# A change to a kernel

A Trainium2 kernel in raw Bass. Each change is traced through the code before it is run; then its result is given, and at the end why.

## The inputs

From the reference program:

~~~python
kernel_name = 'mk_adaln_d1_jaxref_r8_19a4df'
~~~

The reference program's inputs, by name, type and shape:

~~~text
L0_attn_x: float32 [16, 256, 128]
L0_attn_Wq: float32 [128, 128]
L0_attn_Wk: float32 [128, 128]
L0_attn_Wv: float32 [128, 128]
L0_attn_Wo: float32 [128, 128]
L0_ffn_gate_w: float32 [8, 128]
L0_ffn_we_gate: float32 [8, 128, 128]
L0_ffn_we_up: float32 [8, 128, 128]
L0_ffn_we_down: float32 [8, 128, 128]
L0_ffn_ws_gate: float32 [256, 128]
L0_ffn_ws_up: float32 [256, 128]
L0_ffn_ws_down: float32 [128, 256]
L0_c: float32 [16, 128]
L0_wmod: float32 [128, 768]
~~~

## The kernel

This version passes the check below. Parts that the changes do not touch are left out, as marked.

~~~python
from contextlib import ExitStack
import numpy as np
import concourse.bass as bass
from concourse import mybir
F32 = mybir.dt.float32
F32R = mybir.dt.float32r
BF16 = mybir.dt.bfloat16
ALU = mybir.AluOpType
ACT = mybir.ActivationFunctionType
AX_X = mybir.AxisListType.X
P = 128
B, S, D = 16, 256, 128
NT = S // P
H, DK = 16, 8
NA, NG = 4, 4
E, I = 8, 128
NSH = 2
NX = NSH + E
CAP = -(-5 * B * S * 2 // (4 * E))
W = 32
KS = 3 * NG * DK
KM = KS + 2 * NG
NR = 12
NU = 6
NP = 5
NL = 2
NQ = 3
NV = 4
T = 2 * NT
G = B // 2
N = T * P
NH = 4
EPS = 1e-5
NEG = -1e30
SCALE = float(DK) ** -0.5
EULER = 2.718281828459045
ATTENTION_PERIOD, FEED_PERIOD = 16.0, 23.6
ONCE = {
# ... lines 39 to 52 left out
ATTENTION = {
# ... lines 54 to 69 left out
    "pool": """
        rstd 0.00, add 22.38, lo 26.16, late_pool.2 63.19, late_pool.3 63.51, mask.0 66.77, mask.1 69.53,
        mask.2 70.64, mask.3 72.62, mask.4 74.75, mask.5 75.20, x1 95.74""",
    "sp": """
        put 0.00, get_q 0.74, get_k 3.23, get_late 20.93, m_put 25.10""",
}
FEED = {
    "pe": """
        x2_turn 276.66, logits 280.20, counts 290.81, comb_turn 295.93, gu.0 303.78, gu.1 303.91,
        gu.2 308.70, gu.3 311.03, down.0 312.14, down.1 313.07, gu.4 313.46, down.2 314.14, gu.5 314.50,
        gu.6 317.18, down.3 318.00, gu.7 320.87, gu.8 322.31, down.4 322.85, gu.9 323.76, down.5 326.18,
        down.6 327.02, down.7 327.13, down.8 327.77, down.9 332.21, y_turn 340.99""",
    "act": """
        h2 277.02, h2hi 287.89, silu.0 304.82, silu.1 305.25, silu.2 307.37, silu.3 312.57, silu.4 314.50,
        silu.5 315.37, silu.6 315.64, silu.7 318.62, silu.8 319.85, silu.9 325.36, y_copy 333.93""",
    "dve": """
        stats2 285.93, norm2 292.66, route.0 298.98, route.1 304.76, route.2 313.53, comb_copy 316.52,
        h2lo 319.84, hid.0 324.82, hid.1 325.87, hid.2 330.48, hid.3 333.34, hid.4 336.73, hid.5 337.48,
        hid.6 339.02, hid.7 339.75, hid.8 342.36, hid.9 345.99, final 364.86""",
    "pool": """
        rstd2 279.46, rexp 296.07, cum 300.32, weigh.2 323.26, weigh.3 324.08, weigh.4 325.87,
        weigh.5 327.79, weigh.6 328.09, weigh.7 336.61, weigh.8 336.99, weigh.9 337.55""",
    "sp": """
        comb_put 283.84, spread 290.92, store 331.81""",
}
def stages_of(engine):
    due = []
    for plan, period, count in ((ONCE, 0.0, 1), (ATTENTION, ATTENTION_PERIOD, B), (FEED, FEED_PERIOD, G)):
        for entry in filter(None, plan.get(engine, "").split(",")):
            stage, time = entry.split()
            due += [(float(time) + period * n, stage, n) for n in range(count)]
    return [(stage, n) for _, stage, n in sorted(due)]
def run(engine, stages, early=()):
    for stage, n in stages_of(engine):
        name, _, k = stage.partition(".")
        if (name, n) in early:
            continue
        if k:
            stages[name](n, int(k))
        else:
            stages[name](n)
def max_round(r):
    return (r // 3, 2 * (r % 3), 2) if r % 3 < 2 else (r // 3, 0, NG)
def exp_round(r):
    return r // 2, range(2 * (r % 2), 2 * (r % 2) + 2)
def block_kernel(nc, x, wqkv, wo, gate_w, wgu, wd, c, wmod, rope, out):
    gate_rows = nc.dram_tensor("gate_rows", [B, D], F32, kind="Internal").ap()
    qk_rows = nc.dram_tensor("qk_rows", [B, P, 4, S], F32, kind="Internal").ap()
    comb_rows = nc.dram_tensor("comb_rows", [G, T * E * P], F32, kind="Internal").ap()
    with ExitStack() as ctx:
        def sb(name, shape, dt=F32):
            return ctx.enter_context(nc.sbuf_tensor(name, shape, dt))
        def ps(name):
            return ctx.enter_context(nc.psum_tensor(name, [P, 512], F32))
        def sem(name):
            return ctx.enter_context(nc.semaphore(name))
        ps_s = [ps(f"ps_s{n}") for n in range(4)]
        ps_a, ps_b, ps_t, ps_o = ps("ps_a"), ps("ps_b"), ps("ps_t"), ps("ps_o")
        wqkv_sb = sb("wqkv_sb", [P, 3 * D])
        wturn_sb = sb("wturn_sb", [P, 2 * D])
        wqk_hi = sb("wqk_hi", [P, 2, 2 * D], F32R)
        wqk_lo = sb("wqk_lo", [P, 2, 2 * D], F32R)
        wo_sb = sb("wo_sb", [P, D])
        gw_sb = sb("gw_sb", [P, E])
        wgu_hi = sb("wgu_hi", [P, NX * 2 * I], F32R)
        wgu_lo = sb("wgu_lo", [P, NX * 2 * I], F32R)
        wd_sb = sb("wd_sb", [P, NX * D])
        wmod_sb = sb("wmod_sb", [P, 6 * D])
        rope_sb = sb("rope_sb", [P, NT, 2, DK])
        rope_tab = sb("rope_tab", [P, 2, S])
        ident = sb("ident", [P, P])
        ident_b = sb("ident_b", [P, P], BF16)
        mask_q = sb("mask_q", [P, NA, P], BF16)
# ... lines 143 to 152 left out
        gb = sb("gb", [P, B])
        x_all = sb("x_all", [P, B * NT, D])
        gates_ends = sb("gates_ends", [P, B // 2, D])
        gates_mid = sb("gates_mid", [P, B // 2, D], F32R)
# ... lines 157 to 217 left out
        hid = halves(flat_v[(B - 4) % NV]) + halves(flat_v[(B - 3) % NV])
        gy = flat_v[(B - 2) % NV][:, 0:N]
# ... lines 220 to 265 left out
        comb_turned, comb_copied, comb_stored = sem("comb_turned"), sem("comb_copied"), sem("comb_stored")
        comb_spread = [sem(f"comb_spread{p}") for p in range(NQ)]
        gate_ready, up_ready, silu_done, hid_ready, hid_weighed, down_done = (
            sem("gate_ready"), sem("up_ready"), sem("silu_done"), sem("hid_ready"), sem("hid_weighed"),
            sem("down_done"))
        y_copied, y_turned, out_ready, out_stored = (
            sem("y_copied"), sem("y_turned"), sem("out_ready"), sem("out_stored"))
        def comb_all(i):
            return k_apart[(i + B - NQ) % NQ]
        RANKS, COMBS = 10, 7
        PARTS = NX * 2 * I // N
# ... lines 277 to 279 left out
        def _(sp):
            sp.dma_start(c_sb, c).then_inc(c_loaded, 16)
            sp.dma_start(x_all[:, 0:NT, :], x[0].rearrange("(t p) d -> p t d", p=P)).then_inc(x_first, 16)
            sp.dma_start(wmod_sb[:, :], wmod).then_inc(wmod_loaded, 16)
            for dst, src in ((wqkv_sb[:, :], wqkv),
                             (rope_sb[:, :, :, :], rope.rearrange("(t p) a d -> p t a d", p=P))):
                sp.dma_start(dst, src).then_inc(qkv_loaded, 16)
            for dst, src in ((wo_sb[:, :], wo), (gw_sb[:, :], gate_w)):
                sp.dma_start(dst, src).then_inc(weights_loaded, 16)
            tiles = x.rearrange("b (t p) d -> p (b t) d", p=P)
            sp.dma_start(x_all[:, NT:4 * NT, :], tiles[:, NT:4 * NT, :]).then_inc(x_early, 16)
            sp.dma_start(x_all[:, 4 * NT:, :], tiles[:, 4 * NT:, :]).then_inc(x_rest, 16)
            def put_gates(_):
                sp.wait_ge(gates_computed, 1)
                sp.dma_start(gate_rows, gate_mag).then_inc(gates_written, 16)
            def put_ones(_, n):
                sp.wait_ge(ones_made, 1)
                sp.wait_ge(k_clear[n], 1)
                sp.dma_start(k_apart[n][KS:KM, :, :, :].rearrange("r a g q -> r a (g q)").bitcast(F32),
                             max_ones.unsqueeze(1).to_broadcast([2 * NG, NA, NG * S])).then_inc(ones_put[n], 16)
            def load_gates(_):
                sp.wait_ge(gates_written, 16)
                for dst, first in ((gates_ends[:, 0:B // 4, :], 0), (gates_mid[:, :, :].bitcast(F32), B // 4),
                                   (gates_ends[:, B // 4:, :], 3 * B // 4)):
                    rows = gate_rows[first:first + dst.shape[1]].rearrange("b d -> (b d)")
                    sp.dma_start(dst.rearrange("p b d -> p (b d)"), rows.unsqueeze(0).to_broadcast([P, rows.shape[0]])
                                 ).then_inc(gates_loaded, 16)
            def put(b):
                for s, made, stored in ((0, hi_done, hi_stored), (1, lo_done, lo_stored)):
                    sp.wait_ge(made, b + 1)
                    sp.dma_start(qk_rows[b, :, 2 * s:2 * s + 2, :], hilo[:, s, :, :].bitcast(F32)).then_inc(stored, 16)
            def rows_of(b, lo, j):
                return qk_rows[b].rearrange("(a r) (s j) q -> r a s j q", a=NA, s=2)[:, :, lo, j, :]
            def get_q(b):
                if b >= NQ:
                    sp.wait_ge(exp_scores, NR * (b - NQ + 1))
                if b == 0:
                    return
                for slot, lo in enumerate((0, 0, 1)):
                    if slot % 2 == 0:
                        sp.wait_ge(lo_stored if lo else hi_stored, 16 * (b + 1))
                    sp.dma_start(q_all[b % NQ][W * slot:W * slot + W, :, :].bitcast(F32), rows_of(b, lo, 0)
                                 ).then_inc(q_loaded[b % NQ], 16)
            def get_k(b):
                if b < NQ:
                    sp.wait_ge(k_clear[b], 1)
                else:
                    sp.wait_ge(exp_scores, NR * (b - NQ + 1))
                for slot, lo in enumerate((0, 1, 0) if b else (0, 1)):
                    sp.wait_ge(lo_stored if lo else hi_stored, 16 * (b + 1))
                    for g in range(NG):
                        at = W * slot + DK * g
                        sp.dma_start(k_apart[b % NQ][at:at + DK, :, g, :].bitcast(F32),
                                     rows_of(b, lo, 1)[DK * g:DK * g + DK]).then_inc(k_loaded[b % NQ], 16)
            def m_put(b):
                sp.wait_ge(max_copied, b + 1)
                for a in range(NA):
                    sp.dma_start(q_all[b % NQ][KS:KM, a, :].bitcast(F32), mT[2 * NG * a:2 * NG * (a + 1), :]
                                 ).then_inc(max_put, 16)
            def get_late(b):
                sp.wait_ge(hi_stored, 16 * (b + 1))
                sp.wait_ge(lo_stored, 16 * (b + 1))
                if b < NQ:
                    sp.wait_ge(late_clear[b], 1)
                else:
                    sp.wait_ge(exp_scores, NR * (b - NQ + 1))
                for slot, lo in enumerate((0, 1, 0)):
                    sp.dma_start(k_late[b % NQ][W * slot:W * slot + W, :, :].bitcast(F32), rows_of(b, lo, 1)[:, :, P:S]
                                 ).then_inc(late_loaded[b % NQ], 16)
            def comb_put(i):
                sp.wait_ge(comb_copied, i + 1)
                sp.dma_start(comb_rows[i].rearrange("(r p) -> r p", p=P), combT[:, :]).then_inc(comb_stored, 16)
            def spread(i):
                sp.wait_ge(comb_stored, 16 * (i + 1))
                if i < NQ:
                    sp.wait_ge(exp_scores, NR * (B - NQ + i + 1))
                else:
                    sp.wait_ge(hid_weighed, E * (i - NQ + 1))
                sp.dma_start(comb_all(i)[:, :, :, :].rearrange("p a g q -> p (a g q)").bitcast(F32),
                             comb_rows[i].unsqueeze(0).to_broadcast([P, T * E * P])
                             ).then_inc(comb_spread[i % NQ], 16)
            def store(i):
                sp.wait_ge(out_ready, i + 1)
                sp.dma_start(out.rearrange("b (t p) d -> p (b t) d", p=P)[:, T * i:T * i + T, :],
                             x_all[:, T * i:T * i + T, :]).then_inc(out_stored, 16)
            run("sp", {"put_ones": put_ones, "put_gates": put_gates, "load_gates": load_gates, "put": put, "get_q": get_q, "get_k": get_k, "get_late": get_late, "m_put": m_put,
                       "comb_put": comb_put, "spread": spread, "store": store})
            sp.wait_ge(out_stored, 16 * G)
        @block.gpsimd
        def _(pool):
            g = nc.gpsimd
            n = 0
            def link(ins):
                nonlocal n
                n += 1
                ins.then_inc(setup_pool, 1)
                pool.wait_ge(setup_pool, n)
            def variance_power(b, mv, ve, rstd, ready, added, done):
                pool.wait_ge(ready, b + 1)
                g.tensor_scalar(ve[:, :], mv[:, :, 1], EPS, None, ALU.add).then_inc(added, 1)
                pool.wait_ge(added, b + 1)
                g.tensor_tensor(rstd[:, :], ve[:, :], minus_half[:, 0:ve.shape[1]], ALU.pow).then_inc(done, 1)
            def rstd_of(b):
                if b > 0:
                    pool.wait_ge(xn1_ready, NT * b)
                variance_power(b, mv1, ve1, rstd1, ln1_mv, ln1_var, ln1_rstd)
            link(g.memset(ident[:, :], 0.0))
            link(g.affine_select(out=ident[:, :], in_=ident[:, :], compare_op=ALU.not_equal, fill=1.0,
                                 base=0, pattern=[[-1, P]], channel_multiplier=1))
            g.tensor_copy(ident_b[:, :], ident[:, :]).then_inc(ident_ready, 1)
            link(g.memset(minus_half[:, :], -0.5))
            rstd_of(0)
            def mask_rows(_):
                link(g.memset(mask_q[:, :, :], 0.0))
                g.affine_select(out=mask_q[:, :, :], in_=mask_q[:, :, :], compare_op=ALU.is_ge, fill=NEG, base=0,
                                pattern=[[0, NA], [-1, P]], channel_multiplier=1).then_inc(mask_ready, 1)
            def clear_late(_):
                for n in range(NQ):
                    g.memset(k_late[n][:, :, :].bitcast(F32), 1.0).then_inc(late_clear[n], 1)
            def own_rows(_):
# ... lines 400 to 406 left out
                for n, whole in ((1, own_parts[:, 0, :]), (2, own_parts[:, 0, :]), (3, own[:, :])):
                    ins = g.tensor_tensor(whole, own_parts[:, 0, :], own_parts[:, n, :], ALU.add)
                    if n < 3:
                        link(ins)
                ins.then_inc(own_made, 1)
            def late_by_pool(b, g2):
                pool.wait_ge(max_put, 16 * NA * (b + 1))
                pool.wait_ge(q_loaded[b % NQ], 16 * 3 * (b // NQ + 1))
                if b == 0:
                    pool.wait_ge(own_made, 1)
                if b >= NL:
                    pool.wait_ge(exp_scores, NR * (b - NL + 1))
                g.tensor_scalar(q_late[b % NL][0:KM, :, g2, :], q_all[b % NQ][0:KM, :, P:S].bitcast(F32),
                                own[0:KM, g2:g2 + 1], None, ALU.mult).then_inc(late_odd, 1)
            def ones_v(_, n):
                pool.wait_ge(v_clear[n], 1)
                pair = v_ones[n][:, :, :, :].rearrange("p t (c o) w -> p t c o w", o=2)
                for o in range(2):
                    for t in range(NT):
                        g.memset(pair[:, t, :, o, 16 * o + DK:16 * o + 2 * DK], 1.0).then_inc(v_ready_ones[n], 1)
            def ones_rows(_):
                ones = max_ones.rearrange("r (g q) -> r g q", g=NG)
                link(g.memset(ones, 1.0))
                link(g.affine_select(out=ones, in_=ones, compare_op=ALU.is_ge, fill=0.0,
                                     base=0, pattern=[[-2, NG], [0, S]], channel_multiplier=1))
                g.affine_select(out=ones, in_=ones, compare_op=ALU.is_ge, fill=0.0,
                                base=1, pattern=[[2, NG], [0, S]], channel_multiplier=-1).then_inc(ones_made, 1)
            def feed_constants(_):
                link(g.memset(before_b[:, :], 1.0))
                g.affine_select(out=before_b[:, :], in_=before_b[:, :], compare_op=ALU.is_gt, fill=0.0, base=0,
                                pattern=[[1, P]], channel_multiplier=-1).then_inc(route_consts, 1)
                g.memset(ones_b[:, :], 1.0).then_inc(route_consts, 1)
                link(g.memset(past[:, :, :], 0.0))
                link(g.memset(euler[:, :, :], EULER))
                for e in range(E):
                    g.memset(favour[:, e:e + 1], float(E - e)).then_inc(route_consts, 1)
            def add(b):
                pool.wait_ge(roped, 2 * (b + 1))
                if b > 0:
                    pool.wait_ge(hi_done, b)
                    pool.wait_ge(lo_done, b)
                g.tensor_tensor(qk[:, :, :], turned[:, :, 0, :], turned[:, :, 1, :], ALU.add).then_inc(qk_added, 1)
            def lo(b):
                pool.wait_ge(hi_done, b + 1)
                if b > 0:
                    pool.wait_ge(lo_stored, 16 * b)
                g.tensor_tensor(hilo[:, 1, :, :], qk[:, :, :], hilo[:, 0, :, :].bitcast(F32),
                                ALU.subtract).then_inc(lo_done, 1)
            def mask(b, u):
                v = (probs[u][:, :].rearrange("p (a q) -> p a q", a=NA)[:, :, 0:P] if u < NG else
                     probs[u][:, :].rearrange("p (a q) -> p a q", q=P))
                pool.wait_ge(exp_done, NR * b + 2 * u + 2)
                g.affine_select(out=v, in_=v, compare_op=ALU.is_ge, fill=0.0, base=0,
                                pattern=[[0, NA if u < NG else 2 * NA], [1, P]],
                                channel_multiplier=-1).then_inc(exp_masked, 1)
            def x1(b):
                pool.wait_ge(gated_ready, b + 1)
                tiles = x_all[:, NT * b:NT * b + NT, :]
                g.tensor_tensor(tiles, gated[:, :, :], tiles, ALU.add).then_inc(x1_ready, 1)
            def w_low(_, part):
                pool.wait_ge(w_hi_done, part + 1)
                g.tensor_tensor(wgu_lo[:, columns(part)], h2T,
                                wgu_hi[:, columns(part)].bitcast(F32), ALU.subtract).then_inc(w_lo_done, 1)
            def rstd2_of(i):
                if i > 0:
                    pool.wait_ge(xn2_ready, T * i)
                variance_power(i, mv2, ve2, rstd2, ln2_mv, ln2_var, ln2_rstd)
            def rexp(i):
                pool.wait_ge(ldif_done, i + 1)
                if i > 0:
                    pool.wait_ge(comb_steps, COMBS * i)
                g.tensor_tensor(ex[:, :, :], euler[:, :, :], ldif[:, :, :], ALU.pow).then_inc(route_exp, 1)
# ... lines 479 to 488 left out
            def weigh(i, k):
                if k == NSH:
                    pool.wait_ge(comb_spread[i % NQ], 16 * (i // NQ + 1))
                pool.wait_ge(hid_ready, NX * i + k + 1)
                h = hid[(NX * i + k) % NH].rearrange("i (t p) -> i t p", t=T)
                w = comb_all(i)[:, :, :, :].rearrange("i a g q -> i (a g q)").bitcast(F32)
                g.tensor_tensor(h, h, w.rearrange("i (t e p) -> i e t p", t=T, e=E)[:, k - NSH],
                                ALU.mult).then_inc(hid_weighed, 1)
# ... lines 497 to 501 left out
        def _(act):
# ... lines 503 to 506 left out
            def clear_k(_, n):
                s.activation(k_apart[n][:, :, :, :].rearrange("p a g q -> p (a g) q"),
                             zeros.unsqueeze(1).to_broadcast([P, NA * NG, S]), ACT.Copy).then_inc(k_clear[n], 1)
            def clear_v(_, n):
                s.activation(v_ones[n][:, :, :, :].rearrange("p t (c h) w -> p (t c) (h w)", h=DK),
                             zeros.unsqueeze(1).to_broadcast([P, NT * H // DK, S]), ACT.Copy).then_inc(v_clear[n], 1)
            clear_k(0, 0)
            act.wait_ge(qkv_loaded, 16 * 2)
            s.activation(wqk_hi[:, 0, :], wqkv_sb[:, 0:2 * D], ACT.Copy).then_inc(wqk_hi_done, 1)
            act.wait_ge(wturn_ready, 2)
            s.activation(wqk_hi[:, 1, :], wturn_sb[:, :], ACT.Copy).then_inc(wqk_hi_done, 1)
            def modulated(dst, src, b, which):
                return s.activation(dst, src, ACT.Identity, scale=mod[:, b, which:which + 1],
                                    bias=mod[:, b, which + 1:which + 2])
            def h1(b):
                if b == 0:
                    act.wait_ge(mod_stored, 1)
                else:
                    act.wait_ge(v_ready, b)
                    act.wait_ge(h1_lo_done, b)
                act.wait_ge(xT1_ready, b + 1)
                modulated(h1T[:, :], ps_a[:, 0:S], b, 0).then_inc(h1_copied, 1)
            def h1_high(b):
                act.wait_ge(h1_copied, b + 1)
                if b > 0:
                    act.wait_ge(qk_ready, 2 * b)
                s.activation(h1_hi[:, :], h1T[:, :], ACT.Copy).then_inc(h1_hi_done, 1)
            def v_copy(b):
                act.wait_ge(v_ready, b + 1)
# ... lines 536 to 543 left out
            def hi(b):
                act.wait_ge(qk_added, b + 1)
                if b > 0:
                    act.wait_ge(hi_stored, 16 * b)
                s.activation(hilo[:, 0, :, :], qk[:, :, :], ACT.Copy).then_inc(hi_done, 1)
            def get_first(_):
                rows = qk_rows[0].rearrange("(a r) (s j) q -> r a s j q", a=NA, s=2)
# ... lines 551 to 554 left out
                for g in range(NG):
                    at = 2 * W + DK * g
                    s.dma_start(k_apart[0][at:at + DK, :, g, :].bitcast(F32), rows[DK * g:DK * g + DK, :, 0, 1, :]
                                ).then_inc(k_loaded[0], 16)
            def m_copy(b):
                act.wait_ge(max_turned, b + 1)
                if b > 0:
                    act.wait_ge(max_put, 16 * NA * b)
                s.activation(mT[:, :], ps_t[0:2 * H, 0:S], ACT.Copy).then_inc(max_copied, 1)
            def exp(b, r):
                u, half = r // 2, r % 2
                act.wait_ge(exp_scores, NR * b + r + 1)
                if b > 0 and half == 0:
                    act.wait_ge(pv_done, NP * (b - 1) + min(u, NP - 1) + 1)
                elif half == 0 and u == NU - 1:
                    for n in range(NQ):
                        act.wait_ge(ones_put[n], 16)
                s.activation(probs[u][:, 512 * half:512 * half + 512], ps_s[2 + r % 2][:, :], ACT.Exp,
                             scale=SCALE).then_inc(exp_done, 1)
            def late_by_act(b, g):
                act.wait_ge(max_put, 16 * NA * (b + 1))
                act.wait_ge(q_loaded[b % NQ], 16 * 3 * (b // NQ + 1))
                if b == 0:
                    act.wait_ge(own_made, 1)
                if b >= NL:
                    act.wait_ge(exp_scores, NR * (b - NL + 1))
                s.activation(q_late[b % NL][0:KM, :, g, :], q_all[b % NQ][0:KM, :, P:S].bitcast(F32), ACT.Copy,
                             scale=own[0:KM, g:g + 1]).then_inc(late_even, 1)
            def o_copy(b):
                act.wait_ge(pv_done, NP * (b + 1))
                if b > 0:
                    act.wait_ge(o_turned, b)
                s.activation(oT[:, :, :].rearrange("p j q -> p (j q)"), ps_o[:, :], ACT.Copy).then_inc(o_copied, 1)
            def on_copy(b):
                act.wait_ge(on_turned, b + 1)
                if b > 0:
                    act.wait_ge(wo_ready, b)
                s.activation(onT[:, :], ps_t[:, 0:S], ACT.Copy).then_inc(on_copied, 1)
            def load_down(_):
                s.dma_start(wd_sb[:, :], wd).then_inc(ffn_loaded, 16)
            def w_load(_, part):
                if part:
                    act.wait_ge(w_lo_done, part)
                else:
                    act.wait_ge(mod_ready, 1)
                s.dma_start(h2T, wgu[:, columns(part)]).then_inc(w_loaded, 16)
            def w_high(_, part):
                act.wait_ge(w_loaded, 16 * (part + 1))
                s.activation(wgu_hi[:, columns(part)], h2T, ACT.Copy).then_inc(w_hi_done, 1)
            def h2(i):
                act.wait_ge(xT2_ready, i + 1)
                if i > 0:
                    act.wait_ge(h2_lo_done, i)
                    act.wait_ge(logits_ready, i)
                else:
                    act.wait_ge(w_lo_done, PARTS)
                for j in range(2):
                    modulated(h2T[:, S * j:S * j + S], ps_a[:, S * j:S * j + S], 2 * i + j, 2
                              ).then_inc(h2_copied, 1)
            def h2_high(i):
                act.wait_ge(h2_copied, 2 * (i + 1))
                if i >= 2:
                    act.wait_ge(up_ready, NX * (i - 1))
                elif i == 1:
                    act.wait_ge(gated_ready, 3 * B // 4)
                else:
                    act.wait_ge(hi_stored, 16 * B)
                    act.wait_ge(lo_stored, 16 * B)
                s.activation(h2_hi[i % 2][:, :], h2T[:, :], ACT.Copy).then_inc(h2_hi_done, 1)
            def silu_of(i, k):
                act.wait_ge(gate_ready, NX * i + k + 1)
                if NX * i + k >= 2:
                    act.wait_ge(hid_ready, NX * i + k - 1)
                else:
                    act.wait_ge(qk_added, B)
                s.activation(silu[k % 2], ps_s[2 * (k % 2)][:, :], ACT.Silu).then_inc(silu_done, 1)
            def y_copy(i):
                act.wait_ge(down_done, NX * (i + 1))
                if i > 0:
                    act.wait_ge(y_turned, i)
                else:
                    act.wait_ge(pv_done, NP * (B - 1))
                    act.wait_ge(gb_computed, 1)
                for j in range(2):
                    s.activation(gy[:, S * j:S * j + S], ps_b[:, S * j:S * j + S], ACT.Copy,
                                 scale=gb[:, 2 * i + j:2 * i + j + 1]).then_inc(y_copied, 1)
            run("act", {"clear_k": clear_k, "clear_v": clear_v, "load_down": load_down, "get_first": get_first, "w_load": w_load, "w_high": w_high, "h1": h1, "h1_high": h1_high, "v_copy": v_copy, "hi": hi, "m_copy": m_copy, "aexp": exp, "late_act": late_by_act, "o_copy": o_copy,
                        "on_copy": on_copy, "h2": h2, "h2hi": h2_high, "silu": silu_of, "y_copy": y_copy})
        @block.vector
        def _(dve):
            v = nc.vector
            n = 0
            def link(ins):
                nonlocal n
                n += 1
                ins.then_inc(setup_dve, 1)
                dve.wait_ge(setup_dve, n)
            def layer_stats(b, count, first, st, mv, stats, done):
                for t in range(count):
                    v.bn_stats(st[:, t, :], x_all[:, first + t, :]).then_inc(stats, 1)
                dve.wait_ge(stats, count * (b + 1))
                for t in range(count):
                    ins = v.bn_aggr(mv[:, t, :], st[:, t, :])
                ins.then_inc(done, 1)
            def normalised(count, first, mv, rstd, dst, done):
                for t in range(count):
                    v.tensor_scalar(dst[:, t, :], x_all[:, first + t, :], mv[:, t, 0:1], rstd[:, t:t + 1],
                                    ALU.subtract, ALU.mult).then_inc(done, 1)
            def stats(b):
                if b == 0:
                    dve.wait_ge(x_first, 16)
                else:
                    dve.wait_ge(x_early if b < 4 else x_rest, 16)
                    dve.wait_ge(xn1_ready, NT * b)
                    dve.wait_ge(ln1_rstd, b)
                layer_stats(b, NT, NT * b, st1, mv1, ln1_stats, ln1_mv)
            def norm(b):
                dve.wait_ge(ln1_rstd, b + 1)
                if b > 0:
                    dve.wait_ge(xT1_ready, b)
                normalised(NT, NT * b, mv1, rstd1, xn1, xn1_ready)
            def magnitude(raw, minus, sign, out_, done):
                link(v.tensor_scalar(sign, raw, 0.0, 2.0, ALU.is_ge, ALU.mult))
                link(v.tensor_scalar(minus, raw, -1.0, None, ALU.mult))
                link(v.tensor_tensor(raw, minus, raw, ALU.max))
                link(v.tensor_scalar(raw, raw, 0.25, None, ALU.max))
                v.scalar_tensor_tensor(out_, sign, -1.0, raw, ALU.add, ALU.mult).then_inc(done, 1)
            v.memset(zeros, 0.0).then_inc(zeros_made, 1)
            dve.wait_ge(c_tanh, 1)
            link(v.tensor_scalar(c_th, c_th, 1.0, 0.5, ALU.add, ALU.mult))
            v.tensor_tensor(c_silu, c_th, c_sb, ALU.mult).then_inc(c_done, 1)
            stats(0)
            dve.wait_ge(cT_ready, 1)
            v.tensor_copy(cT[:, :], ps_o[:, 0:B]).then_inc(cT_copied, 1)
            norm(0)
            dve.wait_ge(qkv_loaded, 16 * 2)
# ... lines 691 to 698 left out
            dve.wait_ge(mod_ready, 1)
            mv = ps_o[:, 0:4 * B].rearrange("p (k b) -> p b k", b=B)
            for k in range(4):
                v.tensor_scalar(mod[:, :, k], mv[:, :, k], 1.0 if k % 2 == 0 else 0.0, None, ALU.add
                                ).then_inc(setup_dve, 1)
            n += 4
            dve.wait_ge(setup_dve, n)
            v.tensor_copy(gb_raw[:, :], ps_o[:, 4 * B:5 * B]).then_inc(mod_stored, 1)
            dve.wait_ge(rope_turned, 1)
            v.tensor_copy(rope_tab[:, :, :].rearrange("p j q -> p (j q)"), ps_t[:, :]).then_inc(rope_ready, 1)
            v.tensor_copy(gate_raw, ps_o[0:B, P:P + D]).then_inc(mod_stored, 1)
            for j, raw in enumerate((wqkv_sb[:, 0:2 * D], wturn_sb[:, :])):
                dve.wait_ge(wqk_hi_done, j + 1)
                v.tensor_tensor(wqk_lo[:, j, :], raw, wqk_hi[:, j, :].bitcast(F32), ALU.subtract
                                ).then_inc(wqk_lo_done, 1)
            dve.wait_ge(rope_ready, 1)
            def h1_low(b):
                dve.wait_ge(h1_hi_done, b + 1)
                if b > 0:
                    dve.wait_ge(qk_ready, 2 * b)
                v.tensor_tensor(h1_lo[:, :], h1T[:, :], h1_hi[:, :].bitcast(F32), ALU.subtract).then_inc(h1_lo_done, 1)
            def gate_sizes(_):
                dve.wait_ge(mod_stored, 2)
                magnitude(gate_raw, gate_neg, gate_sign, gate_mag, gates_computed)
                magnitude(gb_raw[:, :], gb_neg[:, :], gb_sign[:, :], gb[:, :], gb_computed)
            def rope_turn(b, j):
                bank = (ps_b, ps_a)[j]
                dve.wait_ge(qk_ready, 2 * b + j + 1)
                if b > 0:
                    dve.wait_ge(qk_added, b)
                else:
                    dve.wait_ge(rope_turned, 1)
                v.tensor_tensor(turned[:, j, :, :], bank[:, :].rearrange("p (o q) -> p o q", o=2), rope_tab[:, :, :],
                                ALU.mult).then_inc(roped, 1)
            def row_max(b, r):
                a, head, heads = max_round(r)
                dve.wait_ge(max_scores, NR * b + r + 1)
                if b > 0 and r == 0:
                    dve.wait_ge(max_lo, b)
                v.reduce_max(mx[:, 1 if heads == 2 else 0, NG * a + head:NG * a + head + heads],
                             ps_s[r % 2][:, :].rearrange("p (g q) -> p g q", g=heads), AX_X).then_inc(max_taken, 1)
            def neg(b):
                if b > 0:
                    dve.wait_ge(max_turned, b)
                dve.wait_ge(max_taken, NR * (b + 1))
                v.tensor_scalar(neg_mx[:, :, :, 0], mx[:, :, :], -1.0, None, ALU.mult).then_inc(max_hi, 1)
                dve.wait_ge(max_hi, b + 1)
                v.scalar_tensor_tensor(neg_mx[:, :, :, 1], mx[:, :, :], -1.0, neg_mx[:, :, :, 0].bitcast(F32),
                                       ALU.mult, ALU.subtract).then_inc(max_lo, 1)
            def onorm(b):
                dve.wait_ge(o_turned, b + 1)
                if b > 0:
                    dve.wait_ge(on_turned, b)
                o = ps_t[:, :].rearrange("p (c w) -> p c w", w=2 * DK)
                v.reciprocal(rden[:, :], o[:, :, DK]).then_inc(den_rec, 1)
                dve.wait_ge(den_rec, b + 1)
                v.tensor_tensor(on[:, :, :], o[:, :, 0:DK], rden[:, :].unsqueeze(2).to_broadcast([P, NT * H, DK]),
                                ALU.mult).then_inc(on_ready, 1)
            def gate_of(b):
                if B // 4 <= b < 3 * B // 4:
                    return gates_mid[:, b - B // 4, :].bitcast(F32)
                return gates_ends[:, b if b < B // 4 else b - B // 2, :]
# ... lines 761 to 769 left out
            def stats2(i):
                dve.wait_ge(x1_ready, 2 * i + 2)
                if i > 0:
                    dve.wait_ge(xn2_ready, T * i)
                    dve.wait_ge(ln2_rstd, i)
                layer_stats(i, T, T * i, st2, mv2, ln2_stats, ln2_mv)
            def norm2(i):
                dve.wait_ge(ln2_rstd, i + 1)
                if i > 0:
                    dve.wait_ge(xT2_ready, i)
                else:
                    dve.wait_ge(w_lo_done, PARTS)
                normalised(T, T * i, mv2, rstd2, xn2, xn2_ready)
            def route(i, k):
                (route_logits, route_ranks, route_weights)[k](i)
            wide = lambda t: t[:, :].unsqueeze(2).to_broadcast([P, T, E])
            def route_logits(i):
                dve.wait_ge(logits_ready, i + 1)
                if i > 0:
                    dve.wait_ge(route_exp, i)
                lg = ps_a[:, 0:T * E].rearrange("p (t e) -> p t e", t=T)
                v.reduce_max(lmax[:, :], lg, AX_X).then_inc(lmax_done, 1)
                dve.wait_ge(lmax_done, i + 1)
                v.tensor_tensor(ldif[:, :, :], lg, wide(lmax), ALU.subtract).then_inc(ldif_done, 1)
            def route_ranks(i):
                step = RANKS * i
                def then(ins):
                    nonlocal step
                    step += 1
                    ins.then_inc(rank_steps, 1)
                    dve.wait_ge(rank_steps, step)
# ... lines 801 to 808 left out
                then(v.tensor_tensor(sel1[:, :, :], key1[:, :, :], wide(top1), ALU.is_equal))
                then(v.scalar_tensor_tensor(rest[:, :, :], sel1[:, :, :], 3 * NEG, ldif[:, :, :], ALU.mult, ALU.add))
                then(v.reduce_max(rmax[:, :], rest[:, :, :], AX_X))
                then(v.tensor_tensor(ge2[:, :, :], rest[:, :, :], wide(rmax), ALU.is_ge))
                then(v.tensor_tensor(key2[:, :, :], ge2[:, :, :], fav, ALU.mult))
                then(v.reduce_max(top2[:, :], key2[:, :, :], AX_X))
                then(v.tensor_tensor(sel2[:, :, :], key2[:, :, :], wide(top2), ALU.is_equal))
                then(v.tensor_tensor(sel[:, :, :], sel1[:, :, :], sel2[:, :, :], ALU.add))
                v.tensor_tensor(sel_b[:, :, :], sel1[:, :, :], sel2[:, :, :], ALU.add).then_inc(sel_ready, 1)
            def route_weights(i):
                step = COMBS * i
# ... lines 820 to 825 left out
                dve.wait_ge(comb_steps, step + 3)
                v.scalar_tensor_tensor(wden[:, :], esum[:, :], 1e-20, wsum[:, :], ALU.mult, ALU.add
                                       ).then_inc(comb_steps, 1)
                dve.wait_ge(comb_steps, step + 4)
                v.reciprocal(wrec[:, :], wden[:, :]).then_inc(comb_steps, 1)
                dve.wait_ge(counts_ready, i + 1)
                pos = ps_a[:, T * E:2 * T * E].rearrange("p (t e) -> p t e", t=T)
                v.scalar_tensor_tensor(ekeep[:, :, :], pos, float(CAP), esel[:, :, :], ALU.is_lt, ALU.mult
                                       ).then_inc(comb_steps, 1)
                dve.wait_ge(comb_steps, step + 6)
                if i > 0:
                    dve.wait_ge(comb_turned, i)
                v.tensor_tensor(comb[:, :, :], ekeep[:, :, :], wide(wrec), ALU.mult).then_inc(comb_steps, 1)
            def comb_copy(i):
                dve.wait_ge(comb_turned, i + 1)
                if i > 0:
                    dve.wait_ge(comb_stored, 16 * i)
                v.tensor_copy(combT[:, :], ps_a[0:T * E, P:2 * P]).then_inc(comb_copied, 1)
            def h2_low(i):
                dve.wait_ge(h2_hi_done, i + 1)
                if i >= 2:
                    dve.wait_ge(up_ready, NX * (i - 1))
                v.tensor_tensor(h2_lo[i % 2][:, :], h2T[:, :], h2_hi[i % 2][:, :].bitcast(F32), ALU.subtract
                                ).then_inc(h2_lo_done, 1)
            def hidden(i, k):
                dve.wait_ge(silu_done, NX * i + k + 1)
                dve.wait_ge(up_ready, NX * i + k + 1)
                if NX * i + k >= NH:
                    dve.wait_ge(down_done, NX * i + k - NH + 1)
                else:
                    dve.wait_ge(pv_done, NP * (B - 2))
                v.tensor_tensor(hid[(NX * i + k) % NH], silu[k % 2], ps_s[2 * (k % 2) + 1][:, :],
                                ALU.mult).then_inc(hid_ready, 1)
            def final(i):
                dve.wait_ge(y_turned, i + 1)
                tiles = x_all[:, T * i:T * i + T, :]
                v.tensor_tensor(tiles, ps_t[:, :].rearrange("p (t d) -> p t d", t=T), tiles, ALU.add
                                ).then_inc(out_ready, 1)
            run("dve", {"gate_sizes": gate_sizes, "h1_low": h1_low, "stats": stats, "norm": norm, "rope": rope_turn, "dmax": row_max, "neg": neg,
                        "onorm": onorm, "gated": gated_of, "stats2": stats2, "norm2": norm2, "route": route,
                        "comb_copy": comb_copy, "h2lo": h2_low, "hid": hidden, "final": final}, {("stats", 0), ("norm", 0)})
        @block.tensor
        def _(pe):
            mm = nc.tensor.matmul
            tr = nc.tensor.transpose
            pe.wait_ge(c_done, 1)
            pe.wait_ge(ident_ready, 1)
            tr(ps_o[:, 0:B], c_silu, ident[0:B, 0:B]).then_inc(cT_ready, 1)
            def x_turn(b):
                pe.wait_ge(xn1_ready, NT * (b + 1))
                if b > 0:
                    pe.wait_ge(roped, 2 * b)
                for t in range(NT):
                    ins = tr(ps_a[:, t * P:t * P + P], xn1[:, t, :], ident[:, :])
                ins.then_inc(xT1_ready, 1)
            pe.wait_ge(cT_copied, 1)
            pe.wait_ge(wmod_loaded, 16)
            for n, j in enumerate((1, 0, 4, 3, 5)):
                ins = mm(ps_o[:, B * n:B * n + B], wmod_sb[:, D * j:D * j + D], cT[:, :], start=True, stop=True)
            mm(ps_o[0:B, P:P + D], cT[:, :], wmod_sb[:, 2 * D:3 * D], start=True, stop=True).then_inc(mod_ready, 1)
            x_turn(0)
            pe.wait_ge(rope_spread, 2 * NT)
            for j in range(2):
                for t in range(NT):
                    at = (NT * j + t) * P
                    ins = tr(ps_t[:, at:at + P], rope_rep[:, j, t, :, :].rearrange("p h d -> p (h d)"), ident[:, :])
            ins.then_inc(rope_turned, 1)
            def split_product(dst, w_hi, w_lo, x_hi, x_lo):
                mm(dst, w_hi, x_hi, start=True, stop=False)
                mm(dst, w_hi, x_lo, start=False, stop=False)
                return mm(dst, w_lo, x_hi, start=False, stop=True)
            def gu_product(bank, i, c0):
                return split_product(bank[:, :], wgu_hi[:, c0:c0 + I], wgu_lo[:, c0:c0 + I],
                                     h2_hi[i % 2][:, :], h2_lo[i % 2][:, :])
            def qk_project(b, j):
                bank = (ps_b, ps_a)[j]
                pe.wait_ge(h1_lo_done, b + 1)
                if b == 0:
# ... lines 904 to 910 left out
            def v_project(b):
                pe.wait_ge(roped, 2 * b + 1)
                for t in range(NT):
                    ins = mm(ps_b[:, t * D:t * D + D], h1T[:, t * P:t * P + P], wqkv_sb[:, 2 * D:3 * D],
                             start=True, stop=True)
                ins.then_inc(v_ready, 1)
            def keep_busy(bank, count):
                for _ in range(count):
                    mm(bank[:, :], ident_b[:, :], ident_b[:, :].unsqueeze(1).to_broadcast([P, NG, P]), start=True,
                       stop=True)
            def max_scores_of(b, r):
                a, head, heads = max_round(r)
                if b == 0:
                    if r == 0:
                        pe.wait_ge(mod_stored, 2)
                    keep_busy(ps_o, 1 if r else 12)
                elif b == 1 and r == 0:
                    keep_busy(ps_o, 5)
                t = 1 if heads == 2 else 0
                keys = S if t else P
# ... lines 931 to 937 left out
                view = ps_s[r % 2][:, :].rearrange("p (g q) -> p g q", g=heads)
                mm(view[:, :, keys - P:keys], ident_b[:, :], mask_q[:, 0:heads, :], start=True, stop=False,
                   skip_group_check=True)
                mm(view[:, :, :], q_all[b % NQ][0:KS, a, P * t:P * t + P],
                   k_apart[b % NQ][0:KS, a, head:head + heads, 0:keys], start=False, stop=True,
                   skip_group_check=True).then_inc(max_scores, 1)
            def m_turn(b):
                pe.wait_ge(max_lo, b + 1)
# ... lines 946 to 995 left out
            def o_turn(b):
# ... lines 997 to 1000 left out
                for t in range(NT):
                    for j in range(2):
                        at = (2 * t + j) * P
                        ins = tr(ps_t[:, at:at + P], oT[:, j, t * P:t * P + P], ident[:, :])
                ins.then_inc(o_turned, 1)
            def on_turn(b):
                pe.wait_ge(on_ready, b + 1)
                for t in range(NT):
                    ins = tr(ps_t[:, t * P:t * P + P],
                             on[:, t * H:t * H + H, :].rearrange("p c d -> p (c d)"), ident[:, :])
                ins.then_inc(on_turned, 1)
            def project(b):
                pe.wait_ge(on_copied, b + 1)
                if b == 0:
                    pe.wait_ge(weights_loaded, 16 * 2)
                for t in range(NT):
                    ins = mm(ps_t[:, t * P:t * P + P], onT[:, t * P:t * P + P], wo_sb[:, :], start=True, stop=True)
                ins.then_inc(wo_ready, 1)
            def x2_turn(i):
                pe.wait_ge(xn2_ready, T * (i + 1))
                if i == 0:
                    pe.wait_ge(roped, 2 * B)
                else:
                    pe.wait_ge(comb_copied, i)
                for t in range(T):
                    ins = tr(ps_a[:, t * P:t * P + P], xn2[:, t, :], ident[:, :])
                ins.then_inc(xT2_ready, 1)
            def logits(i):
                pe.wait_ge(h2_copied, 2 * (i + 1))
                for t in range(T):
                    ins = mm(ps_a[:, t * E:t * E + E], h2T[:, t * P:t * P + P], gw_sb[:, :],
                             start=True, stop=True)
                ins.then_inc(logits_ready, 1)
            def counts(i):
                pe.wait_ge(past_steps, (T + 1) * i + T)
                if i == 0:
                    pe.wait_ge(route_consts, 2)
                at = ps_a[:, T * E:2 * T * E]
                mm(at, before_b[:, :], sel_b[:, :, :].rearrange("p t e -> p (t e)"), start=True, stop=False)
                mm(at, ones_b[:, :], past[:, 0:T, :].rearrange("p t e -> p (t e)"), start=False, stop=True
                   ).then_inc(counts_ready, 1)
            def comb_turn(i):
                pe.wait_ge(comb_steps, COMBS * (i + 1))
                tr(ps_a[0:T * E, P:2 * P], comb[:, :, :].rearrange("p t e -> p (t e)"), ident[:, :]
                   ).then_inc(comb_turned, 1)
            def gate_up(i, k):
                if k == 0:
                    pe.wait_ge(h2_hi_done, i + 1)
                    pe.wait_ge(h2_lo_done, i + 1)
                    if i == 0:
                        pe.wait_ge(w_lo_done, PARTS)
                        pe.wait_ge(max_taken, NR * B)
                elif k == 1 and i == 0:
                    pe.wait_ge(exp_done, NR * B)
                if NX * i + k >= 2:
                    pe.wait_ge(silu_done, NX * i + k - 1)
                gu_product(ps_s[2 * (k % 2)], i, 2 * k * I).then_inc(gate_ready, 1)
                if NX * i + k >= 2:
                    pe.wait_ge(hid_ready, NX * i + k - 1)
                gu_product(ps_s[2 * (k % 2) + 1], i, (2 * k + 1) * I).then_inc(up_ready, 1)
            def down(i, k):
                if k < NSH:
                    pe.wait_ge(hid_ready, NX * i + k + 1)
                else:
                    pe.wait_ge(hid_weighed, E * i + k - NSH + 1)
                if k == 0:
                    if i == 0:
                        pe.wait_ge(ffn_loaded, 16)
                        pe.wait_ge(v_copied, 2 * B)
                    else:
                        pe.wait_ge(y_copied, 2 * i)
                mm(ps_b[:, :], wd_sb[:, k * D:k * D + D], hid[(NX * i + k) % NH], start=k == 0,
                   stop=k == NX - 1, skip_group_check=True).then_inc(down_done, 1)
            def y_turn(i):
                pe.wait_ge(y_copied, 2 * (i + 1))
                if i == 0:
                    pe.wait_ge(gated_ready, B)
                else:
                    pe.wait_ge(out_ready, i)
                for t in range(T):
                    ins = tr(ps_t[:, t * P:t * P + P], gy[:, t * P:t * P + P], ident[:, :])
                ins.then_inc(y_turned, 1)
            run("pe", {"x_turn": x_turn, "qk": qk_project, "v": v_project, "max": max_scores_of, "m_turn": m_turn,
                       "exp": exp_scores_of, "values": values, "o_turn": o_turn, "on_turn": on_turn, "wo": project,
                       "x2_turn": x2_turn, "logits": logits, "counts": counts, "comb_turn": comb_turn,
                       "gu": gate_up, "down": down, "y_turn": y_turn}, {("x_turn", 0)})
def kernel(L0_attn_x, L0_attn_Wq, L0_attn_Wk, L0_attn_Wv, L0_attn_Wo, L0_ffn_gate_w, L0_ffn_we_gate,
           L0_ffn_we_up, L0_ffn_we_down, L0_ffn_ws_gate, L0_ffn_ws_up, L0_ffn_ws_down, L0_c, L0_wmod):
    import concourse.bacc as bacc
    from concourse.bass_utils import run_bass_kernel_spmd
    arr = lambda a: np.asarray(a)
    inv_freq = (np.float32(1.0) / np.float32(10000.0) ** (np.arange(0, DK, 2, dtype=np.float32) / np.float32(DK)))
    theta = np.arange(S, dtype=np.float32)[:, None] * inv_freq[None, :].astype(np.float32)
    sign = np.tile(np.array([-1.0, 1.0], np.float32), DK // 2)
    rope = np.stack([np.repeat(np.cos(theta), 2, axis=-1), np.repeat(np.sin(theta), 2, axis=-1) * sign],
                    axis=1).astype(np.float32)
    wo = arr(L0_attn_Wo).reshape(NA, 2, 2, DK, D).transpose(1, 0, 2, 3, 4)
    g = np.concatenate([arr(L0_ffn_ws_gate).reshape(NSH, I, D), arr(L0_ffn_we_gate)])
    u = np.concatenate([arr(L0_ffn_ws_up).reshape(NSH, I, D), arr(L0_ffn_we_up)])
    wgu = np.stack([g, u], axis=1).transpose(3, 0, 1, 2).reshape(D, NX * 2 * I)
    d = np.concatenate([arr(L0_ffn_ws_down).reshape(D, NSH, I).transpose(1, 0, 2), arr(L0_ffn_we_down)])
    wd = d.transpose(2, 0, 1).reshape(I, NX * D)
    arrays = {
        "x": arr(L0_attn_x), "wqkv": np.concatenate([arr(L0_attn_Wq), arr(L0_attn_Wk), arr(L0_attn_Wv)], axis=1),
        "wo": wo.reshape(P, D), "gate_w": arr(L0_ffn_gate_w).T, "wgu": wgu, "wd": wd,
        "c": arr(L0_c), "wmod": arr(L0_wmod), "rope": rope,
    }
    nc = bacc.Bacc("TRN2", target_bir_lowering=False, num_devices=1)
    arrays = {f"in_{k}": np.ascontiguousarray(a) for k, a in arrays.items()}
    ins = [nc.dram_tensor(k, a.shape, F32, kind="ExternalInput").ap() for k, a in arrays.items()]
    out = nc.dram_tensor("out_0", (B, S, D), F32, kind="ExternalOutput").ap()
    block_kernel(nc, *ins, out)
    return run_bass_kernel_spmd(nc, [arrays], core_ids=[0]).results[0]["out_0"]
~~~

## The check

Each version is built for the chip and then run in the instruction-level simulator with its race detector on. The run must end, and the outputs must be finite and agree with the reference within bounds. A version can fail by a data race, a semaphore race, a deadlock, NaN or inf, wrong values, a read of memory that it has not written, or a refusal by the build. The simulator fills memory that was never written with NaN and refuses most reads of bytes that still belong to an earlier tile. The race detector takes semaphore waits and drains, with what follows from them, as order. Queue order serves between TensorE's matmuls and transposes, except in the row-tile case below; on another engine it does not order a compute instruction's write after an earlier compute instruction's read, whatever the distance. It also counts as data races, when nothing orders them, two engines on one PSUM bank and 32-partition quadrant, reads included; two matmuls from different row tiles of one tiling mode into one bank and quadrant; and two Pool instructions in which different Q7 cores both read or both write the same 16 partitions, the cores being counted from each operand's start partition. A wait on an engine's compute instruction covers its earlier compute instructions. Most reads of SBUF or PSUM bytes last written under another tensor's name are refused, padding included.

## Change 1, to the kernel above

~~~diff
--- before.py
+++ after.py
@@ -99,6 +99,8 @@
             stage, time = entry.split()
             due += [(float(time) + period * n, stage, n) for n in range(count)]
     return [(stage, n) for _, stage, n in sorted(due)]
+def pieces(i):
+    return [slice(0, S), slice(S, N)] if i == G - 1 else [slice(0, N)]
 def run(engine, stages, early=()):
     for stage, n in stages_of(engine):
         name, _, k = stage.partition(".")
@@ -359,12 +361,14 @@
                              comb_rows[i].unsqueeze(0).to_broadcast([P, T * E * P])
                              ).then_inc(comb_spread[i % NQ], 16)
             def store(i):
-                sp.wait_ge(out_ready, i + 1)
-                sp.dma_start(out.rearrange("b (t p) d -> p (b t) d", p=P)[:, T * i:T * i + T, :],
-                             x_all[:, T * i:T * i + T, :]).then_inc(out_stored, 16)
+                for j, cols in enumerate(pieces(i)):
+                    tiles = slice(T * i + cols.start // P, T * i + cols.stop // P)
+                    sp.wait_ge(out_ready, i + j + 1)
+                    sp.dma_start(out.rearrange("b (t p) d -> p (b t) d", p=P)[:, tiles, :], x_all[:, tiles, :]
+                                 ).then_inc(out_stored, 16)
             run("sp", {"put_ones": put_ones, "put_gates": put_gates, "load_gates": load_gates, "put": put, "get_q": get_q, "get_k": get_k, "get_late": get_late, "m_put": m_put,
                        "comb_put": comb_put, "spread": spread, "store": store})
-            sp.wait_ge(out_stored, 16 * G)
+            sp.wait_ge(out_stored, 16 * (G + 1))
         @block.gpsimd
         def _(pool):
             g = nc.gpsimd
@@ -636,7 +640,11 @@
                     act.wait_ge(pv_done, NP * (B - 1))
                     act.wait_ge(gb_computed, 1)
                 for j in range(2):
-                    s.activation(gy[:, S * j:S * j + S], ps_b[:, S * j:S * j + S], ACT.Copy,
+                    y = ps_b[:, S * j:S * j + S]
+                    if i == G - 1:
+                        act.wait_ge(down_done, NX * (i + 1) + j)
+                        y = (ps_b, ps_o)[j][:, 0:S]
+                    s.activation(gy[:, S * j:S * j + S], y, ACT.Copy,
                                  scale=gb[:, 2 * i + j:2 * i + j + 1]).then_inc(y_copied, 1)
             run("act", {"clear_k": clear_k, "clear_v": clear_v, "load_down": load_down, "get_first": get_first, "w_load": w_load, "w_high": w_high, "h1": h1, "h1_high": h1_high, "v_copy": v_copy, "hi": hi, "m_copy": m_copy, "aexp": exp, "late_act": late_by_act, "o_copy": o_copy,
                         "on_copy": on_copy, "h2": h2, "h2hi": h2_high, "silu": silu_of, "y_copy": y_copy})
@@ -857,10 +865,12 @@
                 v.tensor_tensor(hid[(NX * i + k) % NH], silu[k % 2], ps_s[2 * (k % 2) + 1][:, :],
                                 ALU.mult).then_inc(hid_ready, 1)
             def final(i):
-                dve.wait_ge(y_turned, i + 1)
-                tiles = x_all[:, T * i:T * i + T, :]
-                v.tensor_tensor(tiles, ps_t[:, :].rearrange("p (t d) -> p t d", t=T), tiles, ALU.add
-                                ).then_inc(out_ready, 1)
+                for j, cols in enumerate(pieces(i)):
+                    dve.wait_ge(y_turned, i + j + 1)
+                    tiles = x_all[:, T * i + cols.start // P:T * i + cols.stop // P, :]
+                    turned_y = (ps_t, ps_a)[j][:, 0:cols.stop - cols.start]
+                    v.tensor_tensor(tiles, turned_y.rearrange("p (t d) -> p t d", d=D), tiles, ALU.add
+                                    ).then_inc(out_ready, 1)
             run("dve", {"gate_sizes": gate_sizes, "h1_low": h1_low, "stats": stats, "norm": norm, "rope": rope_turn, "dmax": row_max, "neg": neg,
                         "onorm": onorm, "gated": gated_of, "stats2": stats2, "norm2": norm2, "route": route,
                         "comb_copy": comb_copy, "h2lo": h2_low, "hid": hidden, "final": final}, {("stats", 0), ("norm", 0)})
@@ -1069,17 +1079,25 @@
                         pe.wait_ge(v_copied, 2 * B)
                     else:
                         pe.wait_ge(y_copied, 2 * i)
-                mm(ps_b[:, :], wd_sb[:, k * D:k * D + D], hid[(NX * i + k) % NH], start=k == 0,
-                   stop=k == NX - 1, skip_group_check=True).then_inc(down_done, 1)
+                for j, cols in enumerate(pieces(i)):
+                    ins = mm((ps_b, ps_o)[j][:, 0:cols.stop - cols.start], wd_sb[:, k * D:k * D + D],
+                             hid[(NX * i + k) % NH][:, cols], start=k == 0, stop=k == NX - 1, skip_group_check=True)
+                    if k == NX - 1 and j == 0:
+                        ins.then_inc(down_done, 1)
+                if k < NX - 1 or i == G - 1:
+                    ins.then_inc(down_done, 1)
             def y_turn(i):
-                pe.wait_ge(y_copied, 2 * (i + 1))
                 if i == 0:
                     pe.wait_ge(gated_ready, B)
                 else:
                     pe.wait_ge(out_ready, i)
-                for t in range(T):
-                    ins = tr(ps_t[:, t * P:t * P + P], gy[:, t * P:t * P + P], ident[:, :])
-                ins.then_inc(y_turned, 1)
+                for j, cols in enumerate(pieces(i)):
+                    if j:
+                        pe.wait_ge(comb_copied, G)
+                    pe.wait_ge(y_copied, 2 * i + cols.stop // S)
+                    for at in range(cols.start, cols.stop, P):
+                        ins = tr((ps_t, ps_a)[j][:, at - cols.start:at - cols.start + P], gy[:, at:at + P], ident[:, :])
+                    ins.then_inc(y_turned, 1)
             run("pe", {"x_turn": x_turn, "qk": qk_project, "v": v_project, "max": max_scores_of, "m_turn": m_turn,
                        "exp": exp_scores_of, "values": values, "o_turn": o_turn, "on_turn": on_turn, "wo": project,
                        "x2_turn": x2_turn, "logits": logits, "counts": counts, "comb_turn": comb_turn,
~~~

### Trace

1. Hunks in order.
   - `pieces(i)`: two column slices, 0:256 and 256:512, for i = G-1 = 7, otherwise one slice 0:512.
   - `store`: one DMA per piece, waits on `out_ready`, increments `out_stored`; x_all tiles and out tiles.
   - The final SP wait: 16*(G+1) = 144.
   - `y_copy`: for i = 7 an added wait on `down_done`, source `ps_b` then `ps_o`; writes gy, increments `y_copied`.
   - `final`: per piece, waits on `y_turned`, reads `ps_t` then `ps_a`, increments `out_ready`.
   - `down`: per piece into `ps_b` then `ps_o`, with the `down_done` increments rearranged.
   - `y_turn`: per piece into `ps_t` then `ps_a`, with waits on `comb_copied` and `y_copied`; increments `y_turned`.

2. Constants: B = 16, S = 256, P = 128, NT = 2, T = 4, G = 8, N = 512, NX = 10, NH = 4. `pieces` uses module names only and is defined at module level.
   For i < 7, `cols` is 0:512, so `cols.start // P` = 0 and `cols.stop // P` = 4. Tiles are T*i to T*i+4, as before.
   For i = 7 the tiles are 28:30 and 30:32. They are disjoint and together cover the last four.

3. Count of `down_done`. At i < 7, k < 9, the line `if k < NX - 1 or i == G - 1` increments once. At k = 9, `if k == NX - 1 and j == 0` increments once and the last condition is false. That gives 10 per group, 70 after i = 6.
   At i = 7, k = 0..8 each gives one, on the j = 1 matmul, reaching 79. At k = 9 the j = 0 matmul gives 80 and the j = 1 matmul 81. No instruction gets two increments.
   `y_copy(7)` waits 80, then `NX * (i + 1) + j` = 80 and 81. Value 80 means `ps_b` holds its full sum, 81 that `ps_o` does.

4. Could `hidden(7, k)` overwrite a hid slot too early, since two matmuls now read it? It waits `NX * i + k - NH + 1`, at most 76 at k = 9. Count 76 is the increment of down(7,5), carried by its j = 1 matmul. The Trainium skill's TensorE page states that matmuls start and complete in program order, so the j = 0 read is over as well. The slot is free.
   Pool's `weigh` comes after `hid_ready`, and so sits behind the same wait.

5. Is the new write of `ps_o` at down(7,0) ordered after its older users? Readers of `ps_o` are DVE in the setup (cT, mod, gate copies) and ACT in `o_copy`. Down(7,0) runs `pe.wait_ge(y_copied, 2 * i)` = 14, met by y_copy(6).
   ACT's y_copy(6) is due at 333.93 + 141.6 = 475.5. The ACT row for `o_copy` is left out, but the attention chain after it ends with Pool's x1(15) at 95.74 + 240 = 335.7. Independently of times, PE passed y_turn(0), due near 341, which waits `gated_ready` 16. `gated_of` and `o_turn` are partly left out, yet on_turn(15) needs onorm(15), which needs `o_turned` 16, the turn of what o_copy(15) wrote. So o_copy(15) was done.
   The DVE setup reads end with `mod_stored` 2, for which PE waits in `max_scores_of(0, 0)`. The old writers (the setup transpose and products, `values` and `keep_busy`) are on TensorE itself, and the o_copy chain separates them from down(7,0). `ps_o` is free.

6. Accumulation. With `start=k == 0`, down(7,0) clears `ps_b` and `ps_o` each for itself: the two open groups lie in two tensors of one bank each, so neither start clears the other's bits. K and M are both 128, so there is one row tile. Each output is 256 fp32 columns from offset 0, half a bank.
   `hid[...][:, cols]` slices a 2-D view of 512 columns, the same view `weigh` splits as "i (t p)". Columns 256:512 are batch 2i+1, so `ps_o[:, 0:256]` belongs to j = 1, scaled by gb[:, 15]. The values agree.

7. Bank conflict at the tail? After increment 80, ACT reads `ps_b` while PE may still run the k = 9, j = 1 matmul into `ps_o`. These are different banks, and nothing on PE writes `ps_b` later. ACT's `ps_o` read waits 81. No pair shares a bank.

8. gy and `y_copied`. y_copy(7) waits `y_turned` 7, given by y_turn(6), the last of seven single increments. PE has y_turn(6) at 482.6 and down(7,9) at 497.4, so no cycle arises. y_turn(7) piece 0 waits 2*7 + 256//256 = 15 and reads gy[:, 0:256]; piece 1 waits 16. For i < 7 the wait is 2i + 2, as before. Each half is read only after its own copy.

9. `ps_t` in y_turn(7): `out_ready` 7 shows final(6) has read it; its one increment per group makes 7. Final(6)'s own wait on DVE is only for y_turn(6). Piece 0 writes columns 0 and 128 of `ps_t`; final(7) reads `ps_t[:, 0:256]` after `y_turned` 8.

10. `ps_a` in y_turn(7), the second new bank. Other engines read it in h2(7) on ACT, and in route_logits(7), route_weights(7) and comb_copy(7) on DVE. DVE times put route.2 at 313.53 before comb_copy at 316.52, and `pe.wait_ge(comb_copied, G)` = 8 means comb_copy(7) is done, which covers the earlier DVE reads. For ACT, h2(7) at 277 + 165 precedes y_copy(7), so the wait on `y_copied` 16 covers it.
    Is a deadlock possible? comb_copy(7), at 481.7, precedes final(6) and final(7) on DVE and needs comb_turn(7), earlier on PE. It always arrives.
    Offsets `at - cols.start` are 0 and 128, inside the bank. DVE's final(7) piece 0 reads `ps_t` while PE writes `ps_a`; piece 1 reads `ps_a` after `y_turned` 9, and PE has nothing left. Each DVE add has one PSUM input and one SBUF input, which is legal.

11. `out_ready` and stores. final(7) increments to 8 and 9; store(7) waits 8 and 9 and sends tiles 28:30 and 30:32. DVE's second add writes only tiles 30:32, which the first DMA does not read. `out_stored` gets 7 + 2 = 9 DMAs, 144, equal to 16*(G+1). It is waited for only at the total, so mixed increments cannot satisfy it early. The local `tiles` in `store` hides the outer one without harm.

12. Weighing: counts, shapes, banks and orders all close. The riskiest new accesses are PE's writes of `ps_o` and `ps_a`, closed by `pe.wait_ge(y_copied, 2 * i)` and `pe.wait_ge(comb_copied, G)`. What remains open is only the left-out lines of attention. The forecast is that the version passes.

Verdict before the run: it passes the check (chance of passing: 94 in 100).

### Result

The version passed the check. It also gave the right result on a Trainium2 chip.

## Why change 1 passed

A near version failed with a data race:

~~~text
PsumBankConflict: PSUM bank conflict (core 0): Activation READ(ps_b) and the earlier PE WRITE(ps_b) both use PSUM bank 5, partitions 0-31, and nothing orders them: the earlier instruction is PE instruction #2361 and engine Activation is only synchronized with PE instructions through #2360.
Prior Instruction I-8379 :  PE Matmult out=[dt.float32@ps_b_set+256:[[512, 128], [1, 256]]] in=[dt.float32@v_ones1_set+768:[[1024, 128], [1, 256]], dt.float32@wd_sb_set+1152:[[1280, 128], [1, 128]]] start_tensor_calc=False stop_tensor_calc=True tile_size=(128, 128) tile_position=(0, 0)  update:S[down_done]++1
[cut]
~~~

From that version to this one (the hunks that bear on the fault; one other is left out):

~~~diff
--- before.py
+++ after.py
@@ -100,6 +100,6 @@
             due += [(float(time) + period * n, stage, n) for n in range(count)]
     return [(stage, n) for _, stage, n in sorted(due)]
-def pieces(s):
-    return [slice(0, S), slice(S, N)] if s == NX * G - 1 else [slice(0, N)]
+def pieces(i):
+    return [slice(0, S), slice(S, N)] if i == G - 1 else [slice(0, N)]
 def run(engine, stages, early=()):
     for stage, n in stages_of(engine):
@@ -635,12 +636,14 @@
                 act.wait_ge(down_done, NX * (i + 1))
                 if i > 0:
-                    act.wait_ge(y_turned, 2 * i)
+                    act.wait_ge(y_turned, i)
                 else:
                     act.wait_ge(pv_done, NP * (B - 1))
                     act.wait_ge(gb_computed, 1)
                 for j in range(2):
-                    if i == G - 1 and j:
+                    y = ps_b[:, S * j:S * j + S]
+                    if i == G - 1:
                         act.wait_ge(down_done, NX * (i + 1) + j)
-                    s.activation(gy[:, S * j:S * j + S], ps_b[:, S * j:S * j + S], ACT.Copy,
+                        y = (ps_b, ps_o)[j][:, 0:S]
+                    s.activation(gy[:, S * j:S * j + S], y, ACT.Copy,
                                  scale=gb[:, 2 * i + j:2 * i + j + 1]).then_inc(y_copied, 1)
             run("act", {"clear_k": clear_k, "clear_v": clear_v, "load_down": load_down, "get_first": get_first, "w_load": w_load, "w_high": w_high, "h1": h1, "h1_high": h1_high, "v_copy": v_copy, "hi": hi, "m_copy": m_copy, "aexp": exp, "late_act": late_by_act, "o_copy": o_copy,
@@ -863,8 +866,9 @@
                                 ALU.mult).then_inc(hid_ready, 1)
             def final(i):
-                for j in range(2):
-                    dve.wait_ge(y_turned, 2 * i + j + 1)
-                    tiles = x_all[:, T * i + NT * j:T * i + NT * j + NT, :]
-                    v.tensor_tensor(tiles, ps_t[:, S * j:S * j + S].rearrange("p (t d) -> p t d", t=NT), tiles, ALU.add
+                for j, cols in enumerate(pieces(i)):
+                    dve.wait_ge(y_turned, i + j + 1)
+                    tiles = x_all[:, T * i + cols.start // P:T * i + cols.stop // P, :]
+                    turned_y = (ps_t, ps_a)[j][:, 0:cols.stop - cols.start]
+                    v.tensor_tensor(tiles, turned_y.rearrange("p (t d) -> p t d", d=D), tiles, ALU.add
                                     ).then_inc(out_ready, 1)
             run("dve", {"gate_sizes": gate_sizes, "h1_low": h1_low, "stats": stats, "norm": norm, "rope": rope_turn, "dmax": row_max, "neg": neg,
@@ -1076,18 +1080,23 @@
                     else:
                         pe.wait_ge(y_copied, 2 * i)
-                for cols in pieces(NX * i + k):
-                    mm(ps_b[:, cols], wd_sb[:, k * D:k * D + D], hid[(NX * i + k) % NH][:, cols], start=k == 0,
-                       stop=k == NX - 1, skip_group_check=True).then_inc(down_done, 1)
+                for j, cols in enumerate(pieces(i)):
+                    ins = mm((ps_b, ps_o)[j][:, 0:cols.stop - cols.start], wd_sb[:, k * D:k * D + D],
+                             hid[(NX * i + k) % NH][:, cols], start=k == 0, stop=k == NX - 1, skip_group_check=True)
+                    if k == NX - 1 and j == 0:
+                        ins.then_inc(down_done, 1)
+                if k < NX - 1 or i == G - 1:
+                    ins.then_inc(down_done, 1)
             def y_turn(i):
                 if i == 0:
                     pe.wait_ge(gated_ready, B)
                 else:
-                    pe.wait_ge(out_ready, 2 * i)
-                for t in range(T):
-                    if t % NT == 0:
-                        pe.wait_ge(y_copied, 2 * i + t // NT + 1)
-                    ins = tr(ps_t[:, t * P:t * P + P], gy[:, t * P:t * P + P], ident[:, :])
-                    if t % NT == NT - 1:
-                        ins.then_inc(y_turned, 1)
+                    pe.wait_ge(out_ready, i)
+                for j, cols in enumerate(pieces(i)):
+                    if j:
+                        pe.wait_ge(comb_copied, G)
+                    pe.wait_ge(y_copied, 2 * i + cols.stop // S)
+                    for at in range(cols.start, cols.stop, P):
+                        ins = tr((ps_t, ps_a)[j][:, at - cols.start:at - cols.start + P], gy[:, at:at + P], ident[:, :])
+                    ins.then_inc(y_turned, 1)
             run("pe", {"x_turn": x_turn, "qk": qk_project, "v": v_project, "max": max_scores_of, "m_turn": m_turn,
                        "exp": exp_scores_of, "values": values, "o_turn": o_turn, "on_turn": on_turn, "wo": project,
~~~

The change lets the last group's first half go on to its scaling copy while the second half is still being computed. It breaks most easily at the end of the last down product. At `down_done` 80, ACT copies the first half, while the k = 9 second-half matmul, which brings 81, may still be writing.

The passing version puts the halves in two banks: `(ps_b, ps_o)[j][:, 0:cols.stop - cols.start]` in `down`, matched by `y = (ps_b, ps_o)[j][:, 0:S]` in `y_copy`.

The near version kept both halves in one bank: `mm(ps_b[:, cols], ...)`, while ACT read `ps_b[:, S * j:S * j + S]`. The message names exactly this. The PE write at `ps_b_set+256` is #2361, ACT is synchronized only through #2360, and both use bank 5. Disjoint columns do not help. The check's text counts two engines on one bank and quadrant as a race, and the skill's PSUM page says such an overlap raises `PSUM_COLLISION`.

The near version likely had the same fault once more (not run past the message). Its `y_turn` signalled the first half and then wrote the second half of `ps_t`, while `final` read `ps_t[:, S * j:S * j + S]`. Here `(ps_t, ps_a)[j]` separates them, and `pe.wait_ge(comb_copied, G)` frees `ps_a` of its last DVE reader.

The trace in hindsight. Step 7 decided it: ACT's `ps_b` read at 80 and the matmul still writing `ps_o` are in different banks; steps 9 and 10 close the same risk for `ps_t` and `ps_a`. Recounted: 70 + 9 + 1 = 80, then 81 for `down_done`; 7 + 2 = 9 stores, 9 × 16 = 144; `y_copied` 15 and 16; `comb_copy(7)` due at 316.52 + 165.2 = 481.72, before `final(6)` at 506.46. Step 5 rested partly on `gated_of`, `o_turn` and the `o_copy` schedule row, which are left out; the simulator pass settles that doubt for the checker. The chip's right result shows that one outcome and does not prove each order.

To carry over. When a PSUM result is split so that another engine may read one half while TensorE still writes the other, check that the halves lie in different banks (or at least in different 32-partition quadrants), and that a borrowed bank's last reader is waited for.
